# A change to a kernel

A Trainium2 kernel in raw Bass. Each change is traced through the code before it is run; then its result is given, and at the end why.

## The inputs

The reference program's inputs, by name, type and shape:

~~~text
L0_attn_x: float32 [8, 256, 128]
L0_attn_Wq: float32 [128, 1024]
L0_attn_Wk: float32 [128, 1024]
L0_attn_Wv: float32 [128, 256]
L0_attn_Wo: float32 [256, 128]
L0_attn_Wg: float32 [128, 8]
L0_attn_bg: float32 [8]
L0_attn_Wog: float32 [128, 256]
L0_ffn_weight: float32 [128, 128]
L0_ffn_bias: float32 [128]
L1_attn_q_w: float32 [128, 128]
L1_attn_q_b: float32 [128]
L1_attn_k_w: float32 [128, 128]
L1_attn_k_b: float32 [128]
L1_attn_v_w: float32 [128, 128]
L1_attn_v_b: float32 [128]
L1_attn_o_w: float32 [128, 128]
L1_attn_o_b: float32 [128]
L1_ffn_router_w: float32 [128, 16]
L1_ffn_wg_r: float32 [16, 128, 32]
L1_ffn_wu_r: float32 [16, 128, 32]
L1_ffn_wd_r: float32 [16, 32, 128]
L1_ffn_wg_s: float32 [2, 128, 64]
L1_ffn_wu_s: float32 [2, 128, 64]
L1_ffn_wd_s: float32 [2, 64, 128]
~~~

## The kernel

This version passes the check below. Parts that the changes do not touch are left out, as marked.

~~~python
from contextlib import ExitStack
import concourse.bass as bass
from concourse import mybir
ALU = mybir.AluOpType
ACT = mybir.ActivationFunctionType
AX = mybir.AxisListType
F32 = mybir.dt.float32
BF16 = mybir.dt.bfloat16
U32 = mybir.dt.uint32
RMAX = bass.bass_isa.ReduceOp.max
P = 128
B, S, D = 8, 256, 128
C = S // P
H, DV = 8, 32
# ... lines 15 to 17 left out
NH, HD = 16, 8
QG = 4
NE, ME = 16, 32
# ... lines 21 to 26 stand in the diff
    import numpy as np
    beta, thr = np.float32(0.95), np.float32(1.0)
    def spikes(cur):
# ... lines 30 to 46 left out
def wait_apart(eng, semaphore, value, met):
    value = value if isinstance(value, int) else eng.to_reg(value)
    eng.wait_ge(*met)
    eng.wait_ge(semaphore, value)
class Chain:
    def __init__(self, eng, sem, index, per):
        self.eng, self.sem, self.index, self.per, self.k = eng, sem, index, per, 0
    def link(self, ins):
        self.k += 1
        ins.then_inc(self.sem, 1)
    def meet(self):
        self.eng.wait_ge(self.sem, self.index * self.per + self.k)
    def __call__(self, ins, met=None):
        self.link(ins)
        value = self.index * self.per + self.k
        if met is None:
            self.eng.wait_ge(self.sem, value)
        else:
            wait_apart(self.eng, self.sem, value, met)
    def end(self):
        assert self.k == self.per, f"{self.k} links, {self.per} counted on"
def fused_layers(nc, a, out):
    x_dram = a["x"].rearrange("b (c p) d -> b p c d", p=P)
    out_dram = out.rearrange("b (c p) d -> b p c d", p=P)
    with ExitStack() as ctx:
        def sb(name, shape, dt=F32):
            return ctx.enter_context(nc.sbuf_tensor(name, shape, dt))
# ... lines 74 to 84 left out
        vb_r, ob_r = rows[:, H + D:H + 2 * D], rows[:, H + 2 * D:H + 3 * D]
        ident, later, upto = cst[:, 0:P], cst[:, P:2 * P], cst[:, 2 * P:3 * P]
        gmask = cst[:, 3 * P:3 * P + 4]
        rev = cst[:, 3 * P + 4:3 * P + 4 + NE]
        head_of = cst[:, 3 * P + 4 + NE:3 * P + 4 + NE + H]
        esel = cst[0:3 * NE, 3 * P + 4 + NE + H:]
        identb = sb("identb", [P, P], BF16)
# ... lines 92 to 94 left out
        wfT = sb("wfT", [P, D], BF16)
        half = sb("half", [P, 2])
        xa = sb("xa", [P, B * C, D])
# ... lines 98 to 100 left out
        lp = sb("lp", [P, B * C, P], BF16)
# ... lines 102 to 105 left out
        wq_t = sb("wq_t", [P, 2, D])
        q8 = sb("q8", [P, B * C, D], BF16)
        xs = sb("xs", [P, 2, C, D]); xT = sb("xT", [P, 2, S])
# ... lines 109 to 114 left out
        rs = sb("rs", [P, C, D]); bn = sb("bn", [P, C, 6]); mv = sb("mv", [P, C, 2]); rstd = sb("rstd", [P, 2, C])
        qy = sb("qy", [P, C, D]); q8T = sb("q8T", [P, S], BF16)
        fb = sb("fb", [P, C, D], BF16)
        x2T = sb("x2T", [P, S]); cur = sb("cur", [P, 3, S])
        n1 = sb("n1", [P, 3, S], BF16); n2 = sb("n2", [P, 3, S], BF16)
        qn = sb("qn", [P, 2, S], BF16); kn = sb("kn", [P, S], BF16); km = sb("km", [P, 2, QG, S], BF16)
        va = sb("va", [P, 2, C, NH, 32])
        ee = sb("ee", [P, 2, 4, C, S])
        tq = sb("tq", [P, QG, C * 4, 32]); rd = sb("rd", [P, QG, C * 4]); on = sb("on", [P, C * 4, QG, HD])
        aT = sb("aT", [P, S])
        arA = sb("arA", [P, C, D]); abn = sb("abn", [P, C, 6]); amv = sb("amv", [P, C, 2]); ars = sb("ars", [P, 2, C])
# ... lines 126 to 132 stand in the diff
        yo = sb("yo", [P, 2, C, D])
        bank = [ctx.enter_context(nc.psum_tensor(f"bank{i}", [P, 512], F32)) for i in range(8)]
        two = [bank[0], bank[2]]
        wqk_in = sem("wqk_in"); w_in = sem("w_in"); w2_in = sem("w2_in"); c_in = sem("c_in"); cst_in = sem("cst_in")
        x0_in = [sem("x0_in_first"), sem("x0_in_second")]; x0T_ps = sem("x0T_ps"); x0T_sb = sem("x0T_sb"); z_ps = sem("z_ps"); z_sb = sem("z_sb")
        am_ps = sem("am_ps"); am_sb = sem("am_sb"); gate = sem("gate"); la_sb = sem("la_sb"); setup = sem("setup")
        half_sb = sem("half_sb")
# ... lines 140 to 148 left out
        q8_sb = sem("q8_sb"); q8T_ps = sem("q8T_ps"); q8T_sb = sem("q8T_sb"); f_ps = sem("f_ps"); f_rd = sem("f_rd")
        x2_sb = sem("x2_sb"); x2T_ps = sem("x2T_ps"); x2T_sb = sem("x2T_sb"); qk_ps = sem("qk_ps"); qk_sb = sem("qk_sb")
        vv_ps = sem("vv_ps"); vv_sb = sem("vv_sb"); qk_n = sem("qk_n"); km_sb = sem("km_sb"); va_sb = sem("va_sb"); xo_sb = sem("xo_sb")
        sc_ps = sem("sc_ps"); e_sb = sem("e_sb"); pv_ps = sem("pv_ps"); tr_sb = sem("tr_sb"); aT_sb = sem("aT_sb")
        w_ps = sem("w_ps"); w_rd = sem("w_rd"); x3_sb = sem("x3_sb"); x3T_ps = sem("x3T_ps"); x3T_sb = sem("x3T_sb")
        lg_ps = sem("lg_ps"); lg_rd = sem("lg_rd"); lge = sem("lge"); cmb_sb = sem("cmb_sb"); cT_ps = sem("cT_ps")
        cT_sb = sem("cT_sb"); cB_ps = sem("cB_ps"); cB_sb = sem("cB_sb"); up_ps = sem("up_ps"); th_sb = sem("th_sb")
        hb_sb = sem("hb_sb"); hc_sb = sem("hc_sb"); dn_ps = sem("dn_ps"); dn_rd = sem("dn_rd"); yo_sb = sem("yo_sb")
        out_done = sem("out_done"); yo_free = sem("yo_free")
        amv_sb = sem("amv_sb"); ars_sb = sem("ars_sb"); cmv_sb = sem("cmv_sb"); crs_sb = sem("crs_sb")
        dmv_sb = sem("dmv_sb"); drs_sb = sem("drs_sb")
        k_q = sem("k_q"); k_a = sem("k_a"); k_lif = sem("k_lif"); k_n = sem("k_n"); k_c = sem("k_c")
        k_top = sem("k_top"); k_up = sem("k_up"); k_d = sem("k_d")
        c3_sb = sem("c3_sb"); k_c3 = sem("k_c3"); k_pa = sem("k_pa"); k_pc = sem("k_pc"); k_pd = sem("k_pd"); k_fin = sem("k_fin")
        def xg(k):
            return gT[:, 0].rearrange("p h t -> p (h t)")[:, k * B * C * D // 2:(k + 1) * B * C * D // 2].rearrange("p (n d) -> p n d", d=D)
# ... lines 165 to 171 left out
        def steps(eng, body):
# ... lines 173 to 176 left out
                body(m * 2, 0)
                body(m * 2 + 1, 1)
            for i in range(B - 2, B + 2):
# ... lines 180 to 187 stand in the diff
            return True, True, True, True
        @block.sync
        def _(sp):
            sp.dma_start(cst[:], a["cst"]).then_inc(cst_in, 16)
            for k in range(2):
                sp.dma_start(xg(k), x_dram[k * B // 2:(k + 1) * B // 2].rearrange("b p c d -> p (b c) d")).then_inc(x0_in[k], 16)
                if k == 0:
                    sp.dma_start(wvg[:], a["wvg"]).then_inc(c_in, 16)
            sp.dma_start(rows[:], a["rows"]).then_inc(c_in, 16)
            for dst, name in ((wqkvo, "wqkvo"), (cols, "cols"), (wr, "wr"), (wup, "wup"), (wdn, "wdn")):
                sp.dma_start(dst[:], a[name]).then_inc(w2_in, 16)
            def load(b, par, p1, p2):
                if p2:
                    sp.wait_ge(r1_sb, b - 1)
                sp.dma_start(xs[:, par], x_dram[bass.ds(b, 1)].rearrange("a p c d -> p (a c) d")).then_inc(x_in[par], 16)
            batches(sp, load)
            def store(b, par, p1, p2):
                sp.wait_ge(yo_sb, b + 1)
                sp.dma_start(out_dram[bass.ds(b, 1)].rearrange("a p c d -> p (a c) d"), yo[:, par]).then_inc(out_done, 16)
# ... lines 207 to 211 left out
        def _(pe):
# ... lines 213 to 228 left out
            pe.wait_ge(c_in, 32)
# ... lines 230 to 360 left out
            def score(i, par, g):
                if g == 0:
                    pe.wait_ge(km_sb, i + 1)
                for half_ in range(2):
                    n = i * 8 + 2 * g + half_ - 1
                    if not (isinstance(n, int) and n < 1):
                        pe.wait_ge(e_sb, n)
                    score_half(i, par, g, half_)
            def values(i, par, g):
                if g == 0:
                    pe.wait_ge(va_sb, i + 1)
                pe.wait_ge(e_sb, i * 8 + 2 * g + 2)
                if g == 2:
                    pe.wait_ge(tr_sb, i * 2 + 1)
                if g == 0 and not (isinstance(i, int) and i < 1):
                    pe.wait_ge(tr_sb, i * 2)
                for c in range(C):
                    for q in range(4):
                        ins = nc.tensor.matmul(bank[4][32 * q:32 * q + 32, (g % 2) * S:(g % 2 + 1) * S],
                                               va[:, par, c, 4 * q + g, :], ee[:, g % 2, q, c, :],
                                               start=(c == 0), stop=(c == C - 1), skip_group_check=True)
                ins.then_inc(pv_ps, 1)
            def step(i, par):
                ahead, core, behind, experts = parts(i)
                aa, cc, mm = i + 1, i - 1, i - 2
                def up(k):
                    bk = up_bank(i, k)
                    for n in range(2):
                        ins = nc.tensor.matmul(bank[bk][:, n * S:(n + 1) * S], wup[:, k, n, :], x3T[:, par, :], start=True, stop=True)
                    ins.then_inc(up_ps, 1)
                def spread(k):
                    for n in range(2):
                        ins = nc.tensor.matmul(bank[6][:, n * S:(n + 1) * S], eselb[:, (2 * k + n) * P:(2 * k + n + 1) * P],
                                               cT[:], start=True, stop=True)
                    ins.then_inc(cB_ps, 1)
                if core:
# ... lines 397 to 404 stand in the diff
                    else:
                        pe.wait_ge(q8_sb, 3)
                        pe.wait_ge(vv_sb, aa)
                    if behind and not (isinstance(i, int) and i < 2):
                        pe.wait_ge(lg_rd, cc)
                    bt = bank[5][:, 0:P].bitcast(BF16)
                    for c in range(C):
# ... lines 412 to 439 stand in the diff
                        pe.wait_ge(f_rd, aa + 1)
                    else:
                        pe.wait_ge(vv_sb, B)
                        pe.wait_ge(lg_rd, cc)
                    for c in range(C):
                        ins = nc.tensor.matmul(bank[5][:, c * P:(c + 1) * P], aT[:, c * P:(c + 1) * P], wqkvo[:, 3, :],
# ... lines 446 to 456 stand in the diff
                        pe.wait_ge(w_rd, cc + 1)
                    for c in range(C):
                        ins = nc.tensor.transpose(bank[5][:, c * P:(c + 1) * P], arA[:, c, :], ident)
                    ins.then_inc(x2T_ps, 1)
                if core:
                    score(i, par, 2)
                if ahead:
                    pe.wait_ge(x2T_sb, aa + 1)
                    for n in range(2):
                        ins = nc.tensor.matmul(bank[5][:, n * S:(n + 1) * S], wqkvo[:, n, :], x2T[:], start=True, stop=True)
                    ins.then_inc(qk_ps, 1)
# ... lines 468 to 484 stand in the diff
                    if ahead:
                        pe.wait_ge(vv_sb, aa + 1)
                    for c in range(C):
                        ins = nc.tensor.transpose(bank[5][:, c * P:(c + 1) * P], crA[:, 1 - par, c, :], ident)
# ... lines 489 to 495 stand in the diff
                    for c in range(C):
                        ins = nc.tensor.matmul(bank[5][:, c * NE:(c + 1) * NE], x3T[:, 1 - par, c * P:(c + 1) * P], wr[:],
# ... lines 498 to 504 stand in the diff
                                pe.wait_ge(hc_sb, mm * (NBLK - 1) + k)
                            src = hc if k else hb
                            ins = nc.tensor.matmul(bank[6][:, c * P:(c + 1) * P], src[:, k, c * P:(c + 1) * P], wdn[:, k, :],
                                                   start=(k == 0), stop=(k == NBLK - 1))
# ... lines 509 to 511 left out
        def _(act):
# ... lines 513 to 533 left out
            nc.scalar.activation(lz[:, 2], lz[:, 1], ACT.Exp, scale=-1.0).then_inc(act_one, 1)
# ... lines 535 to 541 left out
            def attn(b, par, p1, p2):
# ... lines 543 to 570 left out
                nc.scalar.activation(el[:], bank[7][:, 0:256].rearrange("p (g t) -> p g t", g=G2), ACT.Exp).then_inc(we_sb, 1)
# ... lines 572 to 577 left out
            def exps(i, par, g):
                n = i * 4 + g - 1
                if not (isinstance(n, int) and n < 1):
                    act.wait_ge(pv_ps, n)
                for h_ in range(2):
                    act.wait_ge(sc_ps, i * 8 + 2 * g + h_ + 1)
                    for q in (2 * h_, 2 * h_ + 1):
                        ins = nc.scalar.activation(ee[:, g % 2, q], bank[q][:, :].rearrange("p (c t) -> p c t", c=C),
                                                   ACT.Exp, scale=1.0 / (STEPS * STEPS * float(HD) ** 0.5))
                    ins.then_inc(e_sb, 1)
            def step(i, par):
                ahead, core, behind, experts = parts(i)
                aa, cc, mm = i + 1, i - 1, i - 2
                def tanh(k, bk):
                    act.wait_ge(up_ps, mm * NBLK + k + 1)
                    if k >= 2:
                        act.wait_ge(hb_sb, mm * NBLK + k - 1)
                    nc.scalar.activation(th[:, k % 2], bank[bk][:, 0:S], ACT.Tanh, scale=0.5).then_inc(th_sb, 1)
                def spread(k):
                    act.wait_ge(cB_ps, mm * 2 + k + 1)
                    nc.scalar.activation(cB[:, 2 * k:2 * k + 2], bank[6][:, :].rearrange("p (n t) -> p n t", n=2),
                                         ACT.Copy).then_inc(cB_sb, 1)
                if core:
                    exps(i, par, 0)
                if experts:
                    tanh(0, up_bank(i, 0))
                if ahead:
                    act.wait_ge(q8T_ps, aa + 1)
                    if not (isinstance(i, int) and i < 0):
# ... lines 607 to 621 stand in the diff
                        act.wait_ge(vv_ps, aa)
                    nc.scalar.activation(x2T[:], bank[5][:, 0:S], ACT.Copy).then_inc(x2T_sb, 1)
                if core:
                    exps(i, par, 2)
                if ahead:
                    act.wait_ge(qk_ps, aa + 1)
                    if not (isinstance(i, int) and i < 0):
                        act.wait_ge(qk_n, aa)
                    for n in range(2):
# ... lines 631 to 636 stand in the diff
                    act.wait_ge(x3T_ps, cc + 1)
                    nc.scalar.activation(x3T[:, 1 - par], bank[5][:, 0:S], ACT.Copy).then_inc(x3T_sb, 1)
                if core:
                    exps(i, par, 3)
                if ahead:
                    act.wait_ge(qk_n, aa + 1)
                    if not (isinstance(aa, int) and aa < 2):
                        act.wait_ge(pv_ps, aa * 4 - 4)
                    for g in range(QG):
# ... lines 646 to 653 stand in the diff
            nc.gpsimd.memset(half[:], -0.5).then_inc(half_sb, 1)
            nc.gpsimd.memset(va[:], 0.0).then_inc(half_sb, 1)
            gp.wait_ge(half_sb, 2)
            nc.gpsimd.memset(va[:, :, :, :, HD:HD + 1], float(STEPS)).then_inc(half_sb, 1)
            gp.wait_ge(half_sb, 3)
            def take_xT(b, par, p1, p2):
                if p2:
                    wait_apart(gp, s_ps, b * 2 - 2, (half_sb, 3))
                nc.gpsimd.tensor_copy(xT[:, par, :], xTa[:, bass.ds(b, 1), :].rearrange("p a t -> p (a t)")).then_inc(xT_sb, 1)
            gp.wait_ge(x0T_sb, 1)
            take_xT(0, 0, False, False)
            gp.wait_ge(wmax, 1)
            nc.gpsimd.partition_all_reduce(sw[:, 1:2], sw[:, 0:1], P, RMAX).then_inc(wmax_all, 1)
            gp.wait_ge(la_sb, 1)
            def rsqrt(var, tmp, dst, chain, done):
                chain(nc.gpsimd.tensor_scalar(tmp, var, EPS, None, ALU.add))
                nc.gpsimd.tensor_tensor(dst, tmp, half[:, 0:C], ALU.pow).then_inc(done, 1)
            def norm1(b):
                wait_apart(gp, mv_sb, b + 1, (half_sb, 3))
                ch = Chain(gp, c_pow, b, 1)
                rsqrt(mv[:, :, 1], rstd[:, 0], rstd[:, 1], ch, rstd_sb)
                ch.end()
            def attn(b, par, p1, p2):
                if p1:
                    take_xT(b, par, p1, p2)
                    gp.wait_ge(we_ps, b)
                nc.gpsimd.tensor_copy(laB[:].rearrange("p (h v) -> p h v", h=H),
                                      la[:, bass.ds(b * 2 + 1, 1), :].rearrange("p a h -> p (a h)").unsqueeze(2)
                                      .to_broadcast([P, H, DV])).then_inc(laB_sb, 1)
                if p1:
                    norm1(b - 1)
                gp.wait_ge(we_sb, b + 1)
                gp.wait_ge(v_sb, b + 1)
                if p1:
                    gp.wait_ge(st_ps, b)
                nc.gpsimd.tensor_tensor(vw[:].rearrange("p (h v) -> p h v", h=H),
                                        vs[:, par, 0, :].rearrange("p (h v) -> p h v", h=H),
                                        wv[:].unsqueeze(2).to_broadcast([P, H, DV]), ALU.mult).then_inc(vw_sb, 1)
            batches(gp, attn)
            norm1(B - 1)
            gp.wait_ge(xmax, 1)
            nc.gpsimd.partition_all_reduce(sx[:, 1:2], sx[:, 0:1], P, RMAX).then_inc(xmax_all, 1)
            def step(i, par):
                ahead, core, behind, experts = parts(i)
                aa, cc, mm = i + 1, i - 1, i - 2
                def weigh(k):
# ... lines 700 to 728 stand in the diff
                    ch(nc.gpsimd.tensor_scalar(drs[:, 0], dmv[:, :, 1], EPS, None, ALU.add))
                    ch(nc.gpsimd.tensor_tensor(drs[:, 1], drs[:, 0], half[:, 0:C], ALU.pow), met=(half_sb, 3))
                    ch.end()
                    wait_apart(gp, yo_free, mm + 1, (half_sb, 3))
                    for c in range(C):
                        ins = nc.gpsimd.tensor_scalar(yo[:, par, c:c + 1, :], drA[:, c:c + 1, :], dmv[:, c, 0:1], drs[:, 1, c:c + 1],
                                                      ALU.subtract, ALU.mult)
                    ins.then_inc(yo_sb, 1)
            steps(gp, step)
        @block.vector
        def _(dve):
            V = nc.vector
            def quantize(ch, src, scale, y, m, dst):
                ch(V.tensor_scalar(y, src, scale, FP8_MAX, ALU.mult, ALU.min))
                ch(V.tensor_scalar(m.bitcast(U32), y.bitcast(U32), 0x7F800000, None, ALU.bitwise_and))
                ch(V.tensor_scalar(m, m, 2.0 ** -6, 1.5 * 2.0 ** 20, ALU.max, ALU.mult))
                ch(V.scalar_tensor_tensor(y, y, -FP8_MAX, m, ALU.max, ALU.add))
                return V.tensor_tensor(dst, y, m, ALU.subtract)
            def scale_of(ch, s):
                ch(V.tensor_scalar(s[:, 0:1], s[:, 1:2], 1e-12, None, ALU.max))
                ch(V.reciprocal(s[:, 1:2], s[:, 0:1]))
                ch(V.tensor_scalar(s[:, 2:3], s[:, 1:2], FP8_MAX, FP8_MAX, ALU.mult, ALU.min))
                ch(V.reciprocal(s[:, 3:4], s[:, 2:3]))
            one = Chain(dve, dve_one, 0, 100)
            dve.wait_ge(cst_in, 16)
            V.tensor_copy(eselb[:], esel)
            V.tensor_scalar(shut[:], later, -1e30, None, ALU.mult)
            V.tensor_copy(oneh[:], head_of.unsqueeze(2).to_broadcast([P, H, P]))
            V.tensor_copy(identb[:], ident).then_inc(setup, 1)
            one(V.memset(lp[:], 0.0))
            dve.wait_ge(c_in, 32)
            dve.wait_ge(z_ps, 1)
            V.tensor_tensor(lz[:, 0], bank[7][:, 0:B * C * H].rearrange("p (n h) -> p n h", h=H),
                            bg_r.unsqueeze(1).to_broadcast([P, B * C, H]), ALU.add).then_inc(z_sb, 1)
            dve.wait_ge(w_in, 16 * 3)
            one(V.tensor_scalar(wo[:], wo[:], 0.5, None, ALU.mult))
            V.tensor_reduce(sw[:, 0:1], ffw[:], AX.X, ALU.max, apply_absolute_value=True).then_inc(wmax, 1)
            dve.wait_ge(gate, 1)
            V.scalar_tensor_tensor(la[:], lz[:, 3], -1.0, lz[:, 1], ALU.mult, ALU.subtract).then_inc(la_sb, 1)
# ... lines 768 to 773 left out
            V.tensor_copy(lp[:, :, 2 * H:3 * H], cum[:, 1]).then_inc(lp_sb, 1)
# ... lines 775 to 777 left out
            V.tensor_scalar(lnT[:, B:2 * B, :], bt, -1.0, None, ALU.mult).then_inc(lpT2_sb, 1)
# ... lines 779 to 783 left out
            V.tensor_scalar(wdn[:, 0, :], wdn[:, 0, :], 0.5, None, ALU.mult).then_inc(wf_sb, 1)
            def stats(ch, r, bnb, mvb, mv_done):
                for c in range(C):
                    ins = V.bn_stats(bnb[:, c, :], r[:, c, :])
                ch(ins, met=(c_in, 32))
                for c in range(C):
                    ins = V.bn_aggr(mvb[:, c, :], bnb[:, c, :])
                ins.then_inc(mv_done, 1)
# ... lines 792 to 796 left out
            def gate_out(b):
# ... lines 798 to 806 left out
                V.scalar_tensor_tensor(oT[:, :, P:S], ogt[:, :, P:S], 1.0, t1[:], ALU.add, ALU.mult).then_inc(oT_sb, 1)
# ... lines 808 to 816 left out
            def normal(b, ch):
                ch(scaled(rs, mv, rstd, rstd_sb, b, lambda c: xa[:, bass.ds(b * 2 + c, 1), :]))
                ch.link(V.tensor_reduce(amax[:, bass.ds(b, 1)], xa[:, bass.ds(b * 2, 2), :], AX.XY, ALU.max,
                                        apply_absolute_value=True))
                ch.end()
            def attn(b, par, p1, p2):
# ... lines 823 to 825 left out
                for c in range(C):
                    dve.wait_ge(s_ps, b * 2 + c + 1)
                    dve.wait_ge(d_sb, b * 2 + c + 1)
                    for k in range(2):
                        ins = V.tensor_tensor(pp[:, c, 4 * k:4 * k + 4, :], bank[k][:, :].rearrange("p (h t) -> p h t", h=4),
                                              dd[:, c, 4 * k:4 * k + 4, :], ALU.mult)
# ... lines 832 to 838 left out
            V.tensor_reduce(sx[:, 0:1], amax[:, 0:B], AX.X, ALU.max).then_inc(xmax, 1)
            dve.wait_ge(xmax_all, 1)
            scale_of(one, sx)
            one(V.tensor_tensor(scl[:], sx[:, 3:4], sw[:, 3:4], ALU.mult))
            dve.wait_ge(half_sb, 3)
            thr = lif_thresholds()
            def quant(n, b0, b1):
                y, m = (gT[:, k].rearrange("p h t -> p (h t)")[:, 0:(b1 - b0) * S].rearrange("p (c d) -> p c d", d=D)
                        for k in range(2))
# ... lines 848 to 863 stand in the diff
                scaled(qy, amv, ars, ars_sb, aa, lambda c: arA[:, c:c + 1, :]).then_inc(x2_sb, 1)
                ch.end()
            def take_v(aa):
                dve.wait_ge(vv_ps, aa + 1)
                V.tensor_tensor(cur[:, 2, :].rearrange("p (c d) -> p c d", c=C),
                                bank[5][:, 0:S].rearrange("p (c d) -> p c d", c=C),
                                vb_r.unsqueeze(1).to_broadcast([P, C, D]), ALU.add).then_inc(vv_sb, 1)
            def over(n, lo, hi):
                to, before = (n1, n2) if n % 2 == 0 else (n2, n1)
                if n == 0:
                    return V.tensor_scalar(to[:, lo:hi], cur[:, lo:hi], thr[0], None, ALU.is_gt)
                return V.scalar_tensor_tensor(to[:, lo:hi], cur[:, lo:hi], thr[n], before[:, lo:hi], ALU.is_gt, ALU.add)
            def spikes_qk(aa, par):
                if not (isinstance(aa, int) and aa < 2):
                    dve.wait_ge(sc_ps, aa * 8 - 8)
                if not (isinstance(aa, int) and aa < 1):
                    dve.wait_ge(km_sb, aa)
                V.scalar_tensor_tensor(qn[:, par], cur[:, 0], thr[3], n1[:, 0], ALU.is_gt, ALU.add)
                V.scalar_tensor_tensor(kn[:], cur[:, 1], thr[3], n1[:, 1], ALU.is_gt, ALU.add).then_inc(qk_n, 1)
            def spikes_v(aa, par):
                if not (isinstance(aa, int) and aa < 2):
                    dve.wait_ge(pv_ps, aa * 4 - 4)
                V.scalar_tensor_tensor(va[:, par, :, :, 0:HD], cur[:, 2].rearrange("p (c h d) -> p c h d", c=C, h=NH), thr[3],
                                       n1[:, 2].rearrange("p (c h d) -> p c h d", c=C, h=NH), ALU.is_gt, ALU.add)\
                    .then_inc(va_sb, 1)
            def turn(i, pair):
                dve.wait_ge(pv_ps, i * 4 + 2 * pair + 2)
# ... lines 891 to 904 stand in the diff
                V.tensor_tensor(cr[:], bank[5][:, 0:S].rearrange("p (c d) -> p c d", c=C), xa[:, bass.ds(cc * 2, 2), :], ALU.add)\
                    .then_inc(w_rd, 1)
                dve.wait_ge(w_rd, cc + 1)
                ch = Chain(dve, k_c, cc, 1)
                stats(ch, cr, cbn, cmv, cmv_sb)
# ... lines 910 to 947 stand in the diff
                    .then_inc(k_d, 1)
# ... lines 949 to 984 stand in the diff
                    quant(2, 2, B)
                if core:
                    turn(i, 0)
                if ahead:
                    dve.wait_ge(qk_sb, aa + 1)
                    lif = Chain(dve, k_lif, aa, 6)
                    lif.link(over(0, 0, 2))
                if experts:
                    gated(mm, 3, up_bank(i, 3))
                if ahead:
                    if experts:
                        take_v(aa)
                    lif.meet()
                    lif.link(over(1, 0, 2))
                if experts:
                    hidden(mm, 3, up_bank(i, 3))
# ... lines 1001 to 1029 stand in the diff
def kernel(**inputs):
    import numpy as np
    import concourse.bacc as bacc
    from concourse.bass_utils import run_bass_kernel_spmd
    w = {k: np.asarray(v) for k, v in inputs.items()}
    heads = lambda m: m.reshape(D, H, P).transpose(2, 1, 0)
    wide = lambda m: m.transpose(1, 0, 2).reshape(D, -1)
    blocks = lambda m: m.reshape(-1, P, D).transpose(1, 0, 2)
    gates = np.concatenate([wide(w["L1_ffn_wg_s"]), wide(w["L1_ffn_wg_r"])], 1).reshape(D, NBLK, 1, P)
    ups = np.concatenate([wide(w["L1_ffn_wu_s"]), wide(w["L1_ffn_wu_r"])], 1).reshape(D, NBLK, 1, P)
    p = np.arange(P)
    esel = np.zeros((P, NBLK - 1, EPB, ME), np.float32)
    for row in range(3 * NE):
        e = row % NE
        esel[row, e // EPB, e % EPB, :] = 1.0
    cst = np.concatenate([
        np.eye(P), p[:, None] > p[None, :], p[:, None] <= p[None, :],
        (p[:, None] // HD) % QG == np.arange(QG)[None, :],
        np.broadcast_to(np.arange(NE, 0, -1)[None, :], (P, NE)),
        (p[:, None] % H == np.arange(H)[None, :]) & (p[:, None] < 3 * H),
        esel.reshape(P, -1)], 1).astype(np.float32)
    arrays = {
        "x": w["L0_attn_x"],
        "cst": cst,
        "rows": np.broadcast_to(np.concatenate([w["L0_attn_bg"], w["L0_ffn_bias"], w["L1_attn_v_b"], w["L1_attn_o_b"]])[None, :],
                                (P, H + 3 * D)),
        "cols": np.stack([w["L1_attn_q_b"], w["L1_attn_k_b"]], 1),
        "wqT": heads(w["L0_attn_Wq"]), "wkT": heads(w["L0_attn_Wk"]),
# ... lines 1058 to 1073 left out
~~~

## The check

Each version is built for the chip and then run in the instruction-level simulator with its race detector on. The run must end, and the outputs must be finite and agree with the reference within bounds. A version can fail by a data race, a semaphore race, a deadlock, NaN or inf, wrong values, a read of memory that it has not written, or a refusal by the build. The simulator fills memory that was never written with NaN and refuses most reads of bytes that still belong to an earlier tile.

## Change 1, to the kernel above

~~~diff
--- before.py
+++ after.py
@@ -21,6 +21,7 @@
 NBLK = 5
 EPB = P // ME
 EPS = 1e-5
+FLT_MAX = 3.4028234663852886e38
 FP8_MAX = 448.0
 STEPS = 4
 def lif_thresholds():
@@ -126,7 +127,8 @@
         crA = sb("crA", [P, 2, C, D]); cbn = sb("cbn", [P, C, 6]); cmv = sb("cmv", [P, C, 2]); crs = sb("crs", [P, 2, C])
         drA = sb("drA", [P, C, D]); dbn = sb("dbn", [P, C, 6]); dmv = sb("dmv", [P, C, 2]); drs = sb("drs", [P, 2, C])
         x3T = sb("x3T", [P, 2, S]); cr = sb("cr", [P, C, D])
-        lg = sb("lg", [P, 8, C, NE]); ls = sb("ls", [P, 8, C]); comb = sb("comb", [P, C, NE])
+        lg = sb("lg", [P, 5, C, NE]); ls = sb("ls", [P, 4, C]); m8 = sb("m8", [P, C, 8]); two8 = sb("two8", [P, C, 8])
+        comb = sb("comb", [P, C, NE])
         comb3 = sb("comb3", [P, C, 3, NE], BF16); crest = sb("crest", [P, C, NE])
         cT = sb("cT", [3 * NE, S], BF16); cB = sb("cB", [P, NBLK - 1, S])
         th = sb("th", [P, 2, S]); ha = sb("ha", [P, 2, S]); hb = sb("hb", [P, NBLK, S]); hc = sb("hc", [P, NBLK, S])
@@ -180,8 +182,10 @@
                 body(i, i % 2)
         def loads(b, par):
             return b * 8 - 8 * par + 16
+        def alone(i):
+            return isinstance(i, int) and i >= B
         def up_bank(i, k):
-            return (7, 0, 1, 2, 3)[k] if isinstance(i, int) and i >= B else (7, 7, 7, 6, 7)[k]
+            return (7, 0, 1, 2, 3)[k] if alone(i) else (7, 6, 7, 7, 6)[k]
         def parts(i):
             if isinstance(i, int):
                 return tuple(0 <= n < B for n in (i + 1, i, i - 1, i - 2))
@@ -397,8 +401,6 @@
                     score(i, par, 0)
                 if experts:
                     up(0)
-                if behind:
-                    values(cc, 1 - par, 3)
                 if ahead:
                     if isinstance(i, int) and i <= 0:
                         pe.wait_ge(q8_sb, i + 2)
@@ -412,28 +414,35 @@
                         ins = nc.tensor.transpose(bt[:, c * P:(c + 1) * P],
                                                   q8[:, bass.ds(aa * 2 + c, 1), :].rearrange("p a d -> p (a d)"), identb[:])
                     ins.then_inc(q8T_ps, 1)
+                if behind:
+                    values(cc, 1 - par, 3)
                 if experts:
                     wait_apart(pe, dn_rd, mm + 1, (c_in, 32))
-                    pe.wait_ge(c3_sb, mm + 1)
-                    ct = bank[6][:, 0:P].bitcast(BF16)
-                    for c in range(C):
-                        ins = nc.tensor.transpose(ct[0:3 * NE, c * P:(c + 1) * P], comb3[:, c].rearrange("p k e -> p (k e)"), identb[:])
-                    ins.then_inc(cT_ps, 1)
+                    up(1)
                 if ahead:
                     pe.wait_ge(q8T_sb, aa + 1)
                     for c in range(C):
                         ins = nc.tensor.matmul(bank[5][:, c * P:(c + 1) * P], q8T[:, c * P:(c + 1) * P], wfT[:],
                                                start=True, stop=True)
                     ins.then_inc(f_ps, 1)
-                if experts:
-                    pe.wait_ge(cT_sb, mm + 1)
-                    spread(0)
-                    if up_bank(i, 1) == 7:
-                        pe.wait_ge(hb_sb, mm * NBLK + 1)
-                    up(1)
                 if core:
                     score(i, par, 1)
                     values(i, par, 0)
+                if experts:
+                    if up_bank(i, 2) == up_bank(i, 0):
+                        pe.wait_ge(hb_sb, mm * NBLK + 1)
+                    up(2)
+                    if alone(i):
+                        up(3)
+                        up(4)
+                    block1 = mm * NBLK + 2 if isinstance(mm, int) else pe.to_reg(mm * NBLK + 2)
+                    wait_apart(pe, c3_sb, mm + 1, (c_in, 32))
+                    if up_bank(i, 1) == 6:
+                        pe.wait_ge(hb_sb, block1)
+                    ct = bank[6][:, 0:P].bitcast(BF16)
+                    for c in range(C):
+                        ins = nc.tensor.transpose(ct[0:3 * NE, c * P:(c + 1) * P], comb3[:, c].rearrange("p k e -> p (k e)"), identb[:])
+                    ins.then_inc(cT_ps, 1)
                 if behind:
                     pe.wait_ge(aT_sb, cc + 1)
                     if ahead:
@@ -446,11 +455,8 @@
                                                start=True, stop=True)
                     ins.then_inc(w_ps, 1)
                 if experts:
-                    pe.wait_ge(cB_sb, mm * 2 + 1)
-                    spread(1)
-                    if up_bank(i, 2) == 7:
-                        pe.wait_ge(hb_sb, mm * NBLK + 2)
-                    up(2)
+                    pe.wait_ge(cT_sb, mm + 1)
+                    spread(0)
                 if ahead:
                     pe.wait_ge(x2_sb, aa + 1)
                     if behind:
@@ -468,17 +474,19 @@
                 if core:
                     values(i, par, 1)
                 if experts:
-                    pe.wait_ge(cB_sb, mm * 2 + 2)
-                    up(3)
+                    pe.wait_ge(cB_sb, mm * 2 + 1)
+                    spread(1)
+                    if not alone(i):
+                        pe.wait_ge(hb_sb, mm * NBLK + 3)
+                        up(3)
                 if ahead:
                     pe.wait_ge(qk_sb, aa + 1)
                     for c in range(C):
                         ins = nc.tensor.matmul(bank[5][:, c * P:(c + 1) * P], x2T[:, c * P:(c + 1) * P], wqkvo[:, 2, :],
                                                start=True, stop=True)
                     ins.then_inc(vv_ps, 1)
-                if experts:
-                    if up_bank(i, 4) == 7:
-                        pe.wait_ge(hb_sb, mm * NBLK + 3)
+                if experts and not alone(i):
+                    pe.wait_ge(cB_sb, mm * 2 + 2)
                     up(4)
                 if behind:
                     pe.wait_ge(x3_sb, cc + 1)
@@ -489,7 +497,6 @@
                     ins.then_inc(x3T_ps, 1)
                 if core:
                     score(i, par, 3)
-                if core:
                     values(i, par, 2)
                 if behind:
                     pe.wait_ge(x3T_sb, cc + 1)
@@ -498,7 +505,8 @@
                                                start=True, stop=True)
                     ins.then_inc(lg_ps, 1)
                 if experts:
-                    pe.wait_ge(hb_sb, mm * NBLK + 4)
+                    pe.wait_ge(hb_sb, mm * NBLK + 5)
+                    pe.wait_ge(cB_sb, mm * 2 + 2)
                     for c in range(C):
                         for k in range(NBLK):
                             if c == 0 and k:
@@ -607,15 +615,17 @@
                         act.wait_ge(f_ps, aa)
                     nc.scalar.activation(q8T[:], bank[5][:, 0:P].bitcast(BF16), ACT.Copy).then_inc(q8T_sb, 1)
                 if experts:
+                    tanh(1, up_bank(i, 1))
+                if core:
+                    exps(i, par, 1)
+                if experts:
+                    tanh(2, up_bank(i, 2))
+                    if alone(i):
+                        tanh(3, up_bank(i, 3))
+                        tanh(4, up_bank(i, 4))
                     act.wait_ge(cT_ps, mm + 1)
                     nc.scalar.activation(cT[:], bank[6][0:3 * NE, 0:P].bitcast(BF16), ACT.Copy).then_inc(cT_sb, 1)
                     spread(0)
-                    tanh(1, up_bank(i, 1))
-                if core:
-                    exps(i, par, 1)
-                if experts:
-                    spread(1)
-                    tanh(2, up_bank(i, 2))
                 if ahead:
                     act.wait_ge(x2T_ps, aa + 1)
                     if not (isinstance(i, int) and i < 0):
@@ -631,6 +641,8 @@
                         ins = nc.scalar.activation(cur[:, n, :], bank[5][:, n * S:(n + 1) * S], ACT.Identity, bias=cols[:, n:n + 1])
                     ins.then_inc(qk_sb, 1)
                 if experts:
+                    spread(1)
+                if experts and not alone(i):
                     tanh(3, up_bank(i, 3))
                     tanh(4, up_bank(i, 4))
                 if behind:
@@ -646,8 +658,8 @@
                         ins = nc.scalar.activation(km[:, 1 - par, g], kn[:], ACT.Copy, scale=gmask[:, g:g + 1])
                     ins.then_inc(km_sb, 1)
                 if behind:
-                    act.wait_ge(lg_rd, cc + 1)
-                    nc.scalar.activation(lg[:, 1], lg[:, 0], ACT.Exp).then_inc(lge, 1)
+                    act.wait_ge(k_top, cc * 6 + 2)
+                    nc.scalar.activation(lg[:, 2], lg[:, 1], ACT.Exp).then_inc(lge, 1)
             steps(act, step)
         @block.gpsimd
         def _(gp):
@@ -700,29 +712,29 @@
                     gp.wait_ge(hb_sb, mm * NBLK + k + 1)
                     gp.wait_ge(cB_sb, mm * 2 + (k - 1) // 2 + 1)
                     nc.gpsimd.tensor_tensor(hc[:, k], hb[:, k], cB[:, k - 1], ALU.mult).then_inc(hc_sb, 1)
-                if ahead:
-                    wait_apart(gp, amv_sb, aa + 1, (half_sb, 3))
-                    rsqrt(amv[:, :, 1], ars[:, 0], ars[:, 1], Chain(gp, k_pa, aa, 1), ars_sb)
-                if experts:
-                    weigh(1)
-                if ahead:
-                    wait_apart(gp, x2_sb, aa + 1, (half_sb, 3))
-                    nc.gpsimd.tensor_tensor(xa[:, bass.ds(aa * 2, 2), :], arA[:], ob_r.unsqueeze(1).to_broadcast([P, C, D]),
-                                            ALU.add).then_inc(xo_sb, 1)
-                if behind:
-                    wait_apart(gp, cmv_sb, cc + 1, (half_sb, 3))
-                    rsqrt(cmv[:, :, 1], crs[:, 0], crs[:, 1], Chain(gp, k_pc, cc, 1), crs_sb)
-                if experts:
-                    for k in range(2, NBLK):
-                        weigh(k)
-                if behind:
-                    wait_apart(gp, cmb_sb, cc + 1, (half_sb, 3))
-                    ch = Chain(gp, k_c3, cc, 3)
+                if experts:
+                    wait_apart(gp, cmb_sb, mm + 1, (half_sb, 3))
+                    ch = Chain(gp, k_c3, mm, 3)
                     ch(nc.gpsimd.tensor_copy(comb3[:, :, 0], comb[:]))
                     ch(nc.gpsimd.tensor_tensor(crest[:], comb[:], comb3[:, :, 0], ALU.subtract), met=(half_sb, 3))
                     ch(nc.gpsimd.tensor_copy(comb3[:, :, 1], crest[:]))
                     nc.gpsimd.tensor_tensor(comb3[:, :, 2], crest[:], comb3[:, :, 1], ALU.subtract).then_inc(c3_sb, 1)
                     ch.end()
+                if ahead:
+                    wait_apart(gp, amv_sb, aa + 1, (half_sb, 3))
+                    rsqrt(amv[:, :, 1], ars[:, 0], ars[:, 1], Chain(gp, k_pa, aa, 1), ars_sb)
+                if experts:
+                    weigh(1)
+                if ahead:
+                    wait_apart(gp, x2_sb, aa + 1, (half_sb, 3))
+                    nc.gpsimd.tensor_tensor(xa[:, bass.ds(aa * 2, 2), :], arA[:], ob_r.unsqueeze(1).to_broadcast([P, C, D]),
+                                            ALU.add).then_inc(xo_sb, 1)
+                if behind:
+                    wait_apart(gp, cmv_sb, cc + 1, (half_sb, 3))
+                    rsqrt(cmv[:, :, 1], crs[:, 0], crs[:, 1], Chain(gp, k_pc, cc, 1), crs_sb)
+                if experts:
+                    for k in range(2, NBLK):
+                        weigh(k)
                 if experts:
                     wait_apart(gp, dmv_sb, mm + 1, (half_sb, 3))
                     ch = Chain(gp, k_pd, mm, 2)
@@ -848,16 +860,11 @@
                 ch = Chain(dve, k_q, n, 4)
                 quantize(ch, xa[:, b0 * C:b1 * C, :], sx[:, 2:3], y, m, q8[:, b0 * C:b1 * C, :]).then_inc(q8_sb, 1)
                 ch.end()
-            def ffn_a(aa):
+            def take_ffn(aa):
                 dve.wait_ge(f_ps, aa + 1)
                 V.scalar_tensor_tensor(fb[:], bank[5][:, 0:S].rearrange("p (c d) -> p c d", c=C), scl[:, 0:1],
                                        fb_r.unsqueeze(1).to_broadcast([P, C, D]), ALU.mult, ALU.add).then_inc(f_rd, 1)
-                dve.wait_ge(f_rd, aa + 1)
-                ch = Chain(dve, k_a, aa, 2)
-                ch(V.tensor_tensor(qy[:], fb[:], xa[:, bass.ds(aa * 2, 2), :], ALU.add))
-                stats(ch, qy, abn, amv, amv_sb)
-                return ch
-            def ffn_b(aa, ch):
+            def ffn_end(aa, ch):
                 if not (isinstance(aa, int) and aa < 1):
                     dve.wait_ge(x2T_ps, aa)
                     dve.wait_ge(xo_sb, aa)
@@ -891,14 +898,6 @@
                 if not (isinstance(i, int) and i < 1):
                     dve.wait_ge(aT_sb, i)
                 V.transpose(tq[:, 2 * pair:2 * pair + 2].rearrange("p g b r -> p (g b r)"), bank[4][:, :]).then_inc(tr_sb, 1)
-            def attend(cc):
-                dve.wait_ge(tr_sb, cc * 2 + 2)
-                ch = Chain(dve, k_n, cc, 2)
-                ch(V.reciprocal(rd[:], tq[:, :, :, HD]))
-                ch(V.tensor_tensor(on[:].rearrange("p b g d -> p g b d"), tq[:, :, :, 0:HD],
-                                   rd[:].unsqueeze(3).to_broadcast([P, QG, C * 4, HD]), ALU.mult))
-                V.transpose(aT[:], on[:].rearrange("p b g d -> p (b g d)")).then_inc(aT_sb, 1)
-                ch.end()
             def project_a(cc):
                 dve.wait_ge(w_ps, cc + 1)
                 dve.wait_ge(xo_sb, cc + 1)
@@ -910,38 +909,35 @@
                 ch.end()
             def project_b(cc, par):
                 scaled(cr, cmv, crs, crs_sb, cc, lambda c: crA[:, par, c:c + 1, :]).then_inc(x3_sb, 1)
-            def logits(cc):
+            def per_token(t):
+                return t.unsqueeze(2).to_broadcast([P, C, NE])
+            def route_begin(cc):
                 dve.wait_ge(lg_ps, cc + 1)
-                ch = Chain(dve, k_top, cc, 12)
-                lp = bank[5][:, 0:C * NE].rearrange("p (c e) -> p c e", c=C)
-                ch(V.tensor_reduce(ls[:, 0], lp, AX.X, ALU.max))
-                V.tensor_tensor(lg[:, 0], lp, ls[:, 0].unsqueeze(2).to_broadcast([P, C, NE]), ALU.subtract).then_inc(lg_rd, 1)
-                dve.wait_ge(lg_rd, cc + 1)
-                return ch
-            def top2(cc, ch):
-                bc = lambda t: t.unsqueeze(2).to_broadcast([P, C, NE])
-                rv = rev.unsqueeze(1).to_broadcast([P, C, NE])
-                d, e, k1, s1, d2, k2, s2, es = (lg[:, n] for n in range(8))
-                ch(V.scalar_tensor_tensor(k1, d, 0.0, rv, ALU.is_equal, ALU.mult))
-                ch(V.tensor_reduce(ls[:, 1], k1, AX.X, ALU.max))
-                ch(V.tensor_tensor(s1, k1, bc(ls[:, 1]), ALU.is_equal))
-                ch(V.scalar_tensor_tensor(d2, s1, -1e30, d, ALU.mult, ALU.add))
-                ch(V.tensor_reduce(ls[:, 2], d2, AX.X, ALU.max))
-                ch(V.tensor_tensor(s2, d2, bc(ls[:, 2]), ALU.is_equal))
-                ch(V.tensor_tensor(k2, s2, rv, ALU.mult))
-                ch(V.tensor_reduce(ls[:, 3], k2, AX.X, ALU.max))
-                ch(V.tensor_tensor(s2, k2, bc(ls[:, 3]), ALU.is_equal))
-                ch(V.tensor_tensor(k1, s1, s2, ALU.add))
+                V.tensor_copy(lg[:, 0], bank[5][:, 0:C * NE].rearrange("p (c e) -> p c e", c=C)).then_inc(lg_rd, 1)
+            def route_largest(cc):
+                wait_apart(dve, lg_rd, cc + 1, (c_in, 32))
+                for c in range(C):
+                    ins = V.max(m8[:, c, :], lg[:, 0, c, :])
+                return ins
+            def route_less():
+                V.tensor_copy(two8[:, :, 0:2], m8[:, :, 0:2])
+                return V.tensor_tensor(lg[:, 1], lg[:, 0], per_token(m8[:, :, 0]), ALU.subtract)
+            def route_mark():
+                for c in range(C):
+                    ins = V.match_replace(lg[:, 4, c, :], two8[:, c, :], lg[:, 0, c, :], FLT_MAX)
+                return ins
+            def route_pick(cc):
                 dve.wait_ge(lge, cc + 1)
-                V.tensor_reduce(ls[:, 4], e, AX.X, ALU.add)
-                ch(V.tensor_tensor(es, e, k1, ALU.mult))
-                ch.end()
-                ch = Chain(dve, k_up, cc, 3)
-                ch(V.tensor_reduce(ls[:, 5], es, AX.X, ALU.add))
-                ch(V.scalar_tensor_tensor(ls[:, 6], ls[:, 4], 1e-9, ls[:, 5], ALU.mult, ALU.add))
-                ch(V.reciprocal(ls[:, 7], ls[:, 6]))
-                V.scalar_tensor_tensor(comb[:], es, 0.5, bc(ls[:, 7]), ALU.mult, ALU.mult).then_inc(cmb_sb, 1)
-                ch.end()
+                V.tensor_reduce(ls[:, 0], lg[:, 2], AX.X, ALU.add)
+                return V.scalar_tensor_tensor(lg[:, 3], lg[:, 4], FLT_MAX, lg[:, 2], ALU.is_ge, ALU.mult)
+            def route_sum():
+                return V.tensor_reduce(ls[:, 1], lg[:, 3], AX.X, ALU.add)
+            def route_norm():
+                return V.scalar_tensor_tensor(ls[:, 2], ls[:, 0], 1e-9, ls[:, 1], ALU.mult, ALU.add)
+            def route_inverse():
+                return V.reciprocal(ls[:, 3], ls[:, 2])
+            def route_weights():
+                V.scalar_tensor_tensor(comb[:], lg[:, 3], 0.5, per_token(ls[:, 3]), ALU.mult, ALU.mult).then_inc(cmb_sb, 1)
             def gated(cc, k, bk):
                 dve.wait_ge(th_sb, cc * NBLK + k + 1)
                 V.scalar_tensor_tensor(ha[:, k % 2], th[:, k % 2], 1.0, bank[bk][:, 0:S], ALU.add, ALU.mult)\
@@ -949,36 +945,69 @@
             def hidden(cc, k, bk):
                 dve.wait_ge(k_d, cc * NBLK + k + 1)
                 V.tensor_tensor(hb[:, k], ha[:, k % 2], bank[bk][:, S:2 * S], ALU.mult).then_inc(hb_sb, 1)
-            def finish_a(mm, par):
+            def expert_sum(mm, par):
                 dve.wait_ge(dn_ps, mm + 1)
                 if not (isinstance(mm, int) and mm < 1):
                     dve.wait_ge(yo_sb, mm)
                 V.tensor_tensor(drA[:], bank[6][:, 0:S].rearrange("p (c d) -> p c d", c=C), crA[:, par], ALU.add).then_inc(dn_rd, 1)
-                dve.wait_ge(dn_rd, mm + 2)
-                ch = Chain(dve, k_fin, mm, 1)
-                stats(ch, drA, dbn, dmv, dmv_sb)
-                ch.end()
+            def means(r, bnb):
+                for c in range(C):
+                    ins = V.bn_stats(bnb[:, c, :], r[:, c, :])
+                return ins
+            def variances(mvb, bnb, mv_done):
+                for c in range(C):
+                    ins = V.bn_aggr(mvb[:, c, :], bnb[:, c, :])
+                ins.then_inc(mv_done, 1)
             def step(i, par):
                 ahead, core, behind, experts = parts(i)
                 aa, cc, mm = i + 1, i - 1, i - 2
                 if experts:
+                    route = Chain(dve, k_up, mm, 1)
                     gated(mm, 0, up_bank(i, 0))
+                    dve.wait_ge(k_top, mm * 6 + 6)
+                    route.link(route_inverse())
                     hidden(mm, 0, up_bank(i, 0))
+                    route.meet()
+                    route_weights()
+                    route.end()
                 if behind:
                     turn(cc, 1)
-                    attend(cc)
-                if ahead:
-                    links = ffn_a(aa)
                 if experts:
                     gated(mm, 1, up_bank(i, 1))
+                if behind:
+                    heads = Chain(dve, k_n, cc, 2)
+                    dve.wait_ge(tr_sb, cc * 2 + 2)
+                    heads.link(V.reciprocal(rd[:], tq[:, :, :, HD]))
+                if experts:
                     hidden(mm, 1, up_bank(i, 1))
-                if ahead:
-                    ffn_b(aa, links)
+                if behind:
+                    heads.meet()
+                    heads.link(V.tensor_tensor(on[:].rearrange("p b g d -> p g b d"), tq[:, :, :, 0:HD],
+                                               rd[:].unsqueeze(3).to_broadcast([P, QG, C * 4, HD]), ALU.mult))
+                if ahead:
+                    take_ffn(aa)
+                if behind:
+                    heads.meet()
+                    V.transpose(aT[:], on[:].rearrange("p b g d -> p (b g d)")).then_inc(aT_sb, 1)
+                    heads.end()
+                if ahead:
+                    links = Chain(dve, k_a, aa, 2)
+                    dve.wait_ge(f_rd, aa + 1)
+                    links.link(V.tensor_tensor(qy[:], fb[:], xa[:, bass.ds(aa * 2, 2), :], ALU.add))
+                if experts:
+                    gated(mm, 2, up_bank(i, 2))
+                if ahead:
+                    links.meet()
+                    links.link(means(qy, abn))
+                if experts:
+                    hidden(mm, 2, up_bank(i, 2))
+                if ahead:
+                    wait_apart(dve, k_a, aa * 2 + 2, (c_in, 32))
+                    variances(amv, abn, amv_sb)
                 if behind:
                     project_a(cc)
-                if experts:
-                    gated(mm, 2, up_bank(i, 2))
-                    hidden(mm, 2, up_bank(i, 2))
+                if ahead:
+                    ffn_end(aa, links)
                 if behind:
                     project_b(cc, 1 - par)
                 if isinstance(i, int) and i == 0:
@@ -1001,29 +1030,62 @@
                 if ahead:
                     lif.meet()
                     lif.link(over(2, 0, 2))
+                if experts:
+                    gated(mm, 4, up_bank(i, 4))
+                if ahead:
                     lif.meet()
                     spikes_qk(aa, 1 - par)
                     if not experts:
                         take_v(aa)
                 if experts:
-                    gated(mm, 4, up_bank(i, 4))
+                    hidden(mm, 4, up_bank(i, 4))
                 if ahead:
                     dve.wait_ge(vv_sb, aa + 1)
                     lif.link(over(0, 2, 3))
-                if experts:
-                    hidden(mm, 4, up_bank(i, 4))
+                if behind:
+                    route = Chain(dve, k_top, cc, 6)
+                    route_begin(cc)
                 if ahead:
                     lif.meet()
-                    lif(over(1, 2, 3))
-                    lif(over(2, 2, 3))
+                    lif.link(over(1, 2, 3))
+                if behind:
+                    route.link(route_largest(cc))
+                if ahead:
+                    lif.meet()
+                    lif.link(over(2, 2, 3))
+                if behind:
+                    route.meet()
+                    route.link(route_less())
+                if ahead:
+                    lif.meet()
                     spikes_v(aa, 1 - par)
                     lif.end()
                 if behind:
-                    top2(cc, logits(cc))
-                if experts:
-                    finish_a(mm, par)
+                    wait_apart(dve, k_top, cc * 6 + 2, (c_in, 32))
+                    route.link(route_mark())
+                if experts:
+                    expert_sum(mm, par)
+                    final = Chain(dve, k_fin, mm, 1)
+                if behind:
+                    route.meet()
+                    route.link(route_pick(cc))
+                if experts:
+                    dve.wait_ge(dn_rd, mm + 2)
+                    final.link(means(drA, dbn))
+                if behind:
+                    route.meet()
+                    route.link(route_sum())
+                if experts:
+                    wait_apart(dve, k_fin, mm + 1, (c_in, 32))
+                    variances(dmv, dbn, dmv_sb)
+                    final.end()
+                if behind:
+                    route.meet()
+                    route.link(route_norm())
+                    route.end()
                 if isinstance(i, int) and i < 0:
                     quant(1, 1, 2)
+            V.memset(two8[:], -FLT_MAX)
             dve.sem_inc(dn_rd, 1)
             quant(0, 0, 1)
             steps(dve, step)
~~~

### Trace

1. Hunks in order.
 - FLT_MAX is added. `lg` goes from 8 to 5 planes, `ls` from 8 to 4; `m8` and `two8` `[P,C,8]` are new.
 - `alone(i)` is added; `up_bank` becomes (7,6,7,7,6), and stays (7,0,1,2,3) when alone.
 - PE: `values(cc,3)` moves behind the q8 transposes. up(1) moves early into bank 6; up(2) and the cT transposes follow `values(i,0)`; spread(0) and spread(1) move later. The down product waits on hb_sb +5 and cB_sb +2.
 - ACT: tanh, cT and spread are reordered. The router Exp reads `lg[:,1]`, writes `lg[:,2]`, and waits on k_top.
 - Pool: the comb3 chain moves from step cc to the start of step mm.
 - DVE: the router is rewritten with max, match_replace and split chains; the step is interleaved; `two8` gets a memset.

2. Bank 7 in a middle step. `up(0)` writes it first. Its last reader was hidden(3) of the previous step, and that step's down product waited `hb_sb, mm * NBLK + 5`. up(2) waits `hb_sb, mm * NBLK + 1`, because `up_bank(i, 2) == up_bank(i, 0)` is 7 == 7. up(3) waits +3. Each hidden(k) follows tanh(k) and gated(k) through th_sb and k_d, so all readers of the old contents have finished.

3. Bank 6 in a middle step.
 - up(1) waits `dn_rd >= mm+1`. The count starts at 1 from `sem_inc`, so this is expert_sum(mm-1).
 - cT waits block1 = 5mm+2, which is hidden(1). spread(0) waits cT_sb, and spread(1) waits cB_sb 2mm+1.
 - up(4) waits 2mm+2. The down product waits hb_sb 5mm+5, which is hidden(4).
 No write overlaps a read here. The PSUM page of the Trainium skill makes any two engines on one bank and quadrant a collision, so two readers must also be apart: tanh(2) on bank 7 cannot start before hidden(0) has let up(2) go, and tanh(4) on bank 6 cannot start before hidden(1) has let cT, and up(4) behind it, go, while gated(4) waits for tanh(4) through th_sb.

4. Alone steps, i = 8 and 9: up(1..4) write banks 0 to 3. Could ACT still be reading scores of batch 7? At i = 8, `values(cc, 1 - par, 3)` sits before up(1) and waits e_sb 7*8+8 = 64, the last exps. At i = 9 the previous down product waited for all five hidden blocks. Bank 6 then holds only cT, spreads and the down product: cT comes after the dn_rd wait, spread(1) after cB_sb 2mm+1, and the product after 2mm+2.

5. th, ha and the expert counters. up_ps is raised in order 0..4 in both kinds of step. tanh(k) for k >= 2 waits hb_sb 5mm+k-1, so th[k%2] has been used by gated(k-2). For tanh(0) and tanh(1), up_ps implies that PE passed the previous hb_sb +5. gated and hidden remain in order 0,0,1,1,...,4,4, so k_d counts stay right.

6. Is there a cycle in a middle step?
 - PE up(1) needs dn_rd from the step before, so ACT tanh(1) passes. exps(i,1) needs score(i,1) and pv_ps 4i, both before up(2).
 - PE `values(i,0)` needs tr_sb 2i, from turn(cc,1). DVE reaches that after hidden(0) and route_weights, which need only up(0) and tanh(0).
 - PE's cT needs c3_sb. Pool starts the step with cmb_sb mm+1, which route_weights gives before turn.
 - DVE take_ffn needs f_ps, issued before score(i,1). gated(2) needs up(2) and tanh(2), both before cT.
 - project_a needs w_ps; PE gets there after c3_sb, hidden(1), aT_sb and f_rd, all earlier on DVE. ffn_end needs ars_sb from Pool, which comes before weigh(1).
 - project_b needs crs_sb. Pool must first pass weigh(1), which needs ACT spread(0), then x2_sb, which ffn_end gives.
 - gated(3) needs up(3), after spread(1) and hidden(2); ACT runs spread(1) before tanh(3). take_v follows gated(3), and PE issues vv after up(3). gated(4) needs up(4), after cB_sb 2mm+2.
 - lge comes last on ACT, after km, which needs qk_n from spikes_qk, ahead of route_pick.
 Every wait points to something earlier.

7. Alone at i = 8: ACT tanh(4) waits hb_sb 5mm+3 before copying cT. Could DVE be held at project_a before that? hidden(2) stands before project_a, so it is not. PE's W product waits aT_sb, lg_rd and vv_sb B, with nothing from ACT's cT copy.

8. Chain totals. k_top: largest, less, mark, pick, sum, norm = 6. k_up: inverse = 1. k_n = 2; k_a: qy, means = 2, with `ch.end()` in ffn_end. k_fin = 1, k_lif = 6, k_c3 = 3. For mm = 0 the inverse waits k_top 6, reached in step 1, and the last, mm = 7, waits 48, reached in step 8.

9. Router reads. route_largest waits lg_rd; route_less and the ACT Exp follow. Exp waits k_top 6cc+2, so `lg[:,1]` is complete and pick(cc-1) has finished with `lg[:,2]`. The tensor_copy into two8 carries no increment, but the following linked subtraction does, on an engine whose queue the Trainium skill calls strict FIFO, and route_mark waits for that link. `ls[:,0]` is covered the same way by the pick link before route_norm.

10. Does any read find unwritten bytes? two8 columns 2..7 come from `V.memset(two8[:], -FLT_MAX)` before the steps; columns 0..1 come from route_less. m8 is filled for both c. `lg[:,4]` is written by match_replace for both c and read after `route.meet()`. Planes 0..4 and ls 0..3 fit the smaller shapes.

11. Values. Max gives the eight largest of 16, duplicates kept; the top two are replaced by FLT_MAX, and the six fillers should match no logit. `is_ge` FLT_MAX then picks exactly two exponents. The weight is 0.5 e/(e1+e2+1e-9 sum), as before. Ties go to the first index, the old `rev` rule, assuming one match per value. All values are finite, and the operands are fp32 in SBUF.

12. route_weights(mm) comes after expert_sum(mm-1), whose dn_ps depends on cB, cT and hence c3_sb of mm-1, so Pool has finished reading comb and PE reading comb3. pick(cc) writes `lg[:,3]` later in the same step than route_weights(mm) reads it, and behind DVE's own wait for tr_sb 2cc+2, which turn(cc,1) raises after route_weights.

13. Bank 5: q8T, f, W, x2T, qk, vv, x3T and logits keep the guards q8T_sb, f_rd, w_rd, x2T_sb, qk_sb, vv_sb, x3T_sb and lg_rd. Bank 4: `values(cc,3)` writes the half already released at g == 2 by tr_sb. aT is rewritten only after project_a(cc-1) saw w_ps.

14. Weighing: no fault was followed to failure. The riskiest new access is cT into bank 6 behind up(1), closed by `pe.wait_ge(hb_sb, block1)`. Left-out lines and the exact rules for max and match_replace leave some doubt. The forecast is a pass.

Verdict before the run: it passes the check (chance of passing: 86 in 100).

### Result

The version passed the check.

## Why change 1 passed

A near version failed with a data race:

~~~text
PsumBankConflict: PSUM bank conflict (core 0): PE WRITE(bank6) and the earlier Activation READ(bank6) both use PSUM bank 6, partitions 0-31, and nothing orders them: the earlier instruction is Activation instruction #355 and engine PE is only synchronized with Activation instructions through #354.
Prior Instruction I-2425 : ACT Activation wait:S[up_ps]>=27 out=[dt.float32@th_set+256:[[512, 128], [1, 256]]] in=[dt.float32@bank6_set:[[512, 128], [1, 256]], 0, 0.5, 0] func=ActivationFunctionType.Tanh  update:S[th_sb]++1
[cut]
~~~

From that version to this one:

~~~diff
--- before.py
+++ after.py
@@ -183,6 +183,8 @@
         def loads(b, par):
             return b * 8 - 8 * par + 16
+        def alone(i):
+            return isinstance(i, int) and i >= B
         def up_bank(i, k):
-            return (7, 0, 1, 2, 3)[k] if isinstance(i, int) and i >= B else (7, 6, 7, 7, 6)[k]
+            return (7, 0, 1, 2, 3)[k] if alone(i) else (7, 6, 7, 7, 6)[k]
         def parts(i):
             if isinstance(i, int):
@@ -431,5 +433,5 @@
                         pe.wait_ge(hb_sb, mm * NBLK + 1)
                     up(2)
-                    if not ahead:
+                    if alone(i):
                         up(3)
                         up(4)
@@ -475,5 +477,5 @@
                     pe.wait_ge(cB_sb, mm * 2 + 1)
                     spread(1)
-                    if ahead:
+                    if not alone(i):
                         pe.wait_ge(hb_sb, mm * NBLK + 3)
                         up(3)
@@ -484,5 +486,5 @@
                                                start=True, stop=True)
                     ins.then_inc(vv_ps, 1)
-                if experts and ahead:
+                if experts and not alone(i):
                     pe.wait_ge(cB_sb, mm * 2 + 2)
                     up(4)
@@ -619,5 +621,5 @@
                 if experts:
                     tanh(2, up_bank(i, 2))
-                    if not ahead:
+                    if alone(i):
                         tanh(3, up_bank(i, 3))
                         tanh(4, up_bank(i, 4))
@@ -641,5 +643,5 @@
                 if experts:
                     spread(1)
-                if experts and ahead:
+                if experts and not alone(i):
                     tanh(3, up_bank(i, 3))
                     tanh(4, up_bank(i, 4))
~~~

The version holds because the extra banks and the early issue of blocks 3 and 4 are chosen by one test. `alone(i)` is true from i = 8, where `up_bank` spreads the blocks over banks 7, 0, 1, 2 and 3. At i = 7 nothing is ahead, but batch 7 is still core, so the banks remain (7, 6, 7, 7, 6).

The near version tested `if not ahead:` and so issued `up(3)` and `up(4)` at i = 7 straight after `up(2)`. Its `act.wait_ge(up_ps, mm * NBLK + k + 1)` gives 27 for mm = 5 and k = 1, which is i = 7. The output at `th_set+256` agrees with k % 2 = 1. So the named read is `tanh(1)` on bank 6, and the PE write is likely `up(4)`. Before that write PE had waited for `hb_sb` 26, block 0 only, so `tanh(1)` was not ordered with it. This agrees with "only synchronized with Activation instructions through #354".

Here `if alone(i):` is false at i = 7. `up(4)` comes after cT, which waits `hb_sb` 27, and after `pe.wait_ge(cB_sb, mm * 2 + 2)`, which is 12. Both lie after `tanh(1)`.

The rule, from the message and the Trainium skill's PSUM page, is that two engines must not use one bank and quadrant together unordered. The simulator pass settles nothing about the chip.

The trace in hindsight. Step 3 decided it: its bank 6 order, with `up(4)` behind `cB_sb` 2mm+2, is what keeps bank 6 right at i = 7. Steps 2 and 3 were worked for a middle step and step 4 for i = 8 and 9. The boundary i = 7, where the near version failed, was never traced, and step 14 named cT as the riskiest access.

Step 6 is false in "hidden(0) and route_weights, which need only up(0) and tanh(0)": `dve.wait_ge(k_top, mm * 6 + 6)` also stands there. It is met by DVE's six links of the step before, which depended on `lge`, so no cycle follows. The same step lists `c3_sb` among waits "all earlier on DVE"; Pool raises it, after the `cmb_sb` that `route_weights` gives earlier on DVE, so again no cycle follows.

Step 11 rested on a guess about max and match_replace; the pass settles their values for the inputs of this check.

To carry over. When a change moves work earlier under one loop condition and picks its PSUM banks under another, work through the iteration where the two differ, here i = 7, and check each bank's readers against the waits left before the moved write.
